# A change to a kernel

A Trainium2 kernel in Tile for eight cores. Each change is traced through the code before it is run; then its result is given, and at the end why.

## The inputs

From the reference program:

~~~python
kernel_name = 'mk_cond_resid_d1_seqx_r2_b8e4bc'
_drawn_inputs = setup_float32
def setup_float32(seed: int=0):
    np.random.seed(seed)
    _w = jnp.asarray
    def _rec_inputs():
        import jax
        import jax.numpy as jnp
        _rk = jax.random.key(0)
        x = 7.22e-05 + 1 * jax.random.normal(jax.random.fold_in(_rk, 1), (128, 128, 512), jnp.float32)
        _lenS = 128 - jax.random.randint(jax.random.fold_in(_rk, 7), (128,), 0, max(1, 128 // 4) + 1, jnp.int32)
        _lenS2 = 128 - jax.random.randint(jax.random.fold_in(_rk, 8), (128,), 0, max(1, 128 // 4) + 1, jnp.int32)
        cond_8 = jax.random.uniform(jax.random.fold_in(_rk, 11), (128, 8), jnp.float32, 0.0, 0.999837)
        return (x, cond_8)
    x, cond_8 = _rec_inputs()
    def _L0_cond_setup():
        import jax, jax.numpy as jnp
        import numpy as np
        key = jax.random.key(0)
        k1, k2, k3, k4, k5 = jax.random.split(key, 5)
        B, N, T, O, G = (32, 128, 512, 512, 8)
        x = jax.random.normal(k1, (B, N, T), dtype=jnp.float32)
        y = jax.random.uniform(k2, (B, G), dtype=jnp.float32)
        weight = jax.random.normal(k3, (G, O, T), dtype=jnp.float32) * (1.0 / np.sqrt(T))
        mask = jax.random.uniform(k4, (O, T), dtype=jnp.float32)
        bias = jax.random.normal(k5, (O,), dtype=jnp.float32)
        return {'x': x, 'y': y, 'weight': weight, 'mask': mask, 'bias': bias}
    _L0_cond_all = _L0_cond_setup()
    _L0_cond_in = {k: v for k, v in _L0_cond_all.items() if k in ('weight', 'mask', 'bias')}
    del _L0_cond_all
    return {'x': x, 'cond_8': cond_8, 'L0_cond_weight': _L0_cond_in['weight'], 'L0_cond_mask': _L0_cond_in['mask'], 'L0_cond_bias': _L0_cond_in['bias']}
def setup_float32(seed=0):
    import zlib
    import numpy as np
    out = dict(_drawn_inputs(seed))
    spreads = {}
    factors = {}
    for name, (base, spread) in spreads.items():
        noise = np.random.default_rng([zlib.crc32(name.encode()), seed]).standard_normal(out[name].shape)
        drawn = base * np.exp(spread * noise) if base else spread * noise
        out[name] = jnp.asarray(drawn.astype(out[name].dtype))
    for name, factor in factors.items():
        out[name] = (out[name] * factor).astype(out[name].dtype)
    return out
def setup_inputs():
    return {k: jnp.asarray(v).astype(jnp.bfloat16) for k, v in setup_float32(0).items()}
~~~

## The kernel

This version passes the check below.

~~~python
import numpy as np
import ml_dtypes
from concourse import mybir
from concourse.libnrt import get_dma_mask_from_physical
from concourse.replica_groups import CoreAddress, logical_to_physical_core_id
BF = mybir.dt.bfloat16
F32 = mybir.dt.float32
MULT = mybir.AluOpType.mult
ADD = mybir.AluOpType.add
PE, ACT, DVE, POOL, SP = (
    mybir.EngineType.PE,
    mybir.EngineType.Activation,
    mybir.EngineType.DVE,
    mybir.EngineType.Pool,
    mybir.EngineType.SP,
)
def input_shard_spec():
    return {
        "x": (("core_a", "core_b", "hbm"), None, None),
        "cond_8": (("core_a", "core_b", "hbm"), None),
    }
def _phys(arm, rank):
    return logical_to_physical_core_id(arm.logical - arm.logical % 8 + rank, arm.node_id_4)
def _consts():
    c = np.zeros((128, 144), np.float32)
    c[:, :128] = np.eye(128)
    for p in range(128):
        c[p, 128 + p // 8] = 1.0
    return c.astype(ml_dtypes.bfloat16)
def kernel(tc, ins, outs):
    nc = tc.nc
    x, y, w = ins["x"], ins["cond_8"], ins["L0_cond_weight"]
    mask, bias, out = ins["L0_cond_mask"], ins["L0_cond_bias"], outs[0]
    cdram = nc.inline_tensor(_consts(), name="consts")
    with (
        tc.sbuf_pool(name="keep", bufs=1) as keep,
        tc.sbuf_pool(name="wbp", bufs=6) as wbp,
        tc.psum_pool(name="pf", bufs=4) as pf,
        tc.psum_pool(name="po", bufs=3) as po,
        tc.psum_pool(name="pt", bufs=1) as pt,
    ):
        recv = keep.tile([128, 7, 8, 1024], BF, name="recv")
        cst = keep.tile([128, 144], BF, name="cst")
        ysb = keep.tile([16, 8], BF, name="ysb")
        brow = keep.tile([1, 512], BF, name="brow")
        ones = keep.tile([1, 128], BF, name="ones")
        yrep = keep.tile([16, 16, 8], BF, name="yrep")
        ybd = keep.tile([128, 16, 16], BF, name="ybd")
        bsb = keep.tile([128, 512], BF, name="bsb")
        xs = [[keep.tile([128, 4, 256], BF, name=f"x{u}{h}") for h in range(2)] for u in range(4)]
        xt = [keep.tile([128, 4, 4, 128], BF, name=f"xt{u}") for u in range(4)]
        wq = [keep.tile([128, 8, 512], BF, name=f"w{q}") for q in range(4)]
        mt = [keep.tile([128, 4, 128], BF, name=f"mt{q}") for q in range(4)]
        ident, delta = cst[:, :128], cst[:, 128:144]
        mraw = [xt[2][:, 0:2].rearrange("p (s w) b n -> p s w (b n)", w=1), xt[3][:, :, 2:4, :].rearrange("p (s w) b n -> p s w (b n)", w=2)]
        shared = [recv[:], wq[2][:], wq[3][:]]
        with (
            tc.manual_schedule(engines={PE, ACT, DVE, POOL, SP}),
            tc.collective(replica_groups=[list(range(8))], shared_outs=shared, sems=24) as cc,
        ):
            def load_x(u, b0=0, b1=4, queue=nc.sync):
                for h in range(2):
                    queue.dma_start(
                        out=xs[u][h][:, b0:b1, :],
                        in_=x[4 * u + b0 : 4 * u + b1, :, 256 * h : 256 * h + 256].rearrange("b n o -> n b o"),
                    )
            def load_m(h, queue=nc.sync):
                for s in range(2):
                    o = 256 * h + 128 * s
                    queue.dma_start(
                        out=mraw[h][:, s], in_=mask[o : o + 128, :].rearrange("p (w t) -> p w t", w=h + 1)
                    )
            def load_w(q, c0=0, c1=8, queue=nc.sync):
                queue.dma_start(
                    out=wq[q][:, c0:c1, :].rearrange("p c t -> p (c t)"),
                    in_=w[:, 128 * q : 128 * q + 128, :].rearrange("g (j c) t -> j g c t", c=8)[:, :, c0:c1, :]
                    .rearrange("j g c t -> j g (c t)"),
                )
            def push(arm, out_ap, in_ap, sem):
                root = _phys(arm, 0)
                cc.remote_dma(
                    out_ap,
                    in_ap,
                    remote_sem=sem,
                    pid=CoreAddress.from_physical(root).pnc,
                    routing_id=arm.pa.rid,
                    dma_engine_mask=get_dma_mask_from_physical(arm.pa.phys, root),
                )
            def engines(arm, rank):
                return bin(get_dma_mask_from_physical(_phys(arm, rank), _phys(arm, 0))).count("1")
            def weights():
                return wbp.tile([128, 4, 4, 128], BF, name="wb")
            def bank():
                return pf.tile([128, 512], F32, name="fp")
            nc.gpsimd.memset(ones[:], 1.0)
            nc.sync.dma_start(out=cst[:], in_=cdram[:])
            load_w(0, 0, 4)
            nc.sync.dma_start(out=ysb[:], in_=y[:])
            load_m(0)
            nc.sync.dma_start(out=brow[:], in_=bias[:].unsqueeze(0))
            load_x(0, 0, 2)
            load_w(0, 4, 8)
            load_w(1, 0, 6)
            load_w(1, 6, 8)
            load_x(0, 2, 4)
            load_x(1)
            load_x(2)
            zero = weights()
            nc.vector.memset(zero[:, 0], 0.0)
            wp = bank()
            for _ in range(9):
                nc.tensor.matmul(
                    wp[:],
                    zero[:, 0, 0, :],
                    zero[:, 0].rearrange("p b o -> p (b o)"),
                    start=True,
                    stop=True,
                    skip_group_check=True,
                )
            yp = po.tile([128, 512], F32, name="op")
            nc.vector.tensor_copy(yrep[:], ysb[:].unsqueeze(1).to_broadcast([16, 16, 8]))
            nc.tensor.matmul(
                yp[:, :16], yrep[:].rearrange("b j g -> b (j g)"), ident[:16, :16], start=True, stop=True
            )
            nc.vector.tensor_tensor(
                out=ybd[:],
                in0=yp[:, :16].unsqueeze(2).to_broadcast([128, 16, 16]),
                in1=delta.unsqueeze(1).to_broadcast([128, 16, 16]),
                op=MULT,
            )
            def mask_t(h):
                p = pt.tile([128, 1024], BF, name="tp")
                for s in range(2):
                    for t in range(4):
                        nc.tensor.transpose(
                            p[:, (4 * s + t) * 128 : (4 * s + t) * 128 + 128],
                            mraw[h][:, s, t * (h + 1) // 4, 128 * (t % (4 // (h + 1))) : 128 * (t % (4 // (h + 1))) + 128],
                            ident,
                        )
                for s in range(2):
                    nc.scalar.copy(mt[2 * h + s][:].rearrange("p t o -> p (t o)"), p[:, 512 * s : 512 * s + 512])
            def bias_rows():
                p = po.tile([128, 512], F32, name="op")
                nc.tensor.matmul(p[:], ones[:], brow[:], start=True, stop=True)
                nc.vector.tensor_copy(bsb[:], p[:])
            def x_t(u, pairs=(0, 1)):
                for pair in pairs:
                    p = pt.tile([128, 1024], BF, name="tp")
                    for t in range(4):
                        for bb in range(2):
                            nc.tensor.transpose(
                                p[:, (2 * t + bb) * 128 : (2 * t + bb) * 128 + 128],
                                xs[u][t // 2][:, 2 * pair + bb, 128 * (t % 2) : 128 * (t % 2) + 128],
                                ident,
                            )
                    nc.scalar.copy(
                        xt[u][:, :, 2 * pair : 2 * pair + 2, :],
                        p[:].rearrange("p (t b n) -> p t b n", t=4, b=2),
                    )
            def add_bias(u, h, b0=0, b1=4):
                nc.gpsimd.tensor_tensor(
                    out=xs[u][h][:, b0:b1, :],
                    in0=xs[u][h][:, b0:b1, :],
                    in1=bsb[:, 256 * h : 256 * h + 256].unsqueeze(1).to_broadcast([128, b1 - b0, 256]),
                    op=ADD,
                )
            def form_mm(p, u, q, t, c0=0, c1=8):
                pv = p[:].rearrange("p (b j c) -> p c b j", b=4, c=8)
                for c in range(c0, c1):
                    nc.tensor.matmul(
                        pv[:, c],
                        wq[q][:, c, 128 * t : 128 * t + 128],
                        ybd[:, 4 * u : 4 * u + 4, :],
                        start=True,
                        stop=True,
                        skip_group_check=True,
                    )
            def form_out(ps, wb, q, b0=0, b1=4, ts=(0, 1, 2, 3)):
                def parts(t):
                    return (
                        wb[:, t, b0:b1, :],
                        ps[t][:].rearrange("p (b o) -> p b o", b=4)[:, b0:b1, :],
                        mt[q][:, t, :].unsqueeze(1).to_broadcast([128, b1 - b0, 128]),
                    )
                for t in ts[1::2]:
                    dst, src, _ = parts(t)
                    nc.scalar.copy(dst, src)
                for t in ts[::2]:
                    dst, src, msk = parts(t)
                    nc.vector.tensor_tensor(out=dst, in0=src, in1=msk, op=MULT)
            def form_end(wb, q, b0=0, b1=4):
                nc.vector.tensor_tensor(
                    out=wb[:, 1::2, b0:b1, :],
                    in0=wb[:, 1::2, b0:b1, :],
                    in1=mt[q][:, 1::2, :].unsqueeze(2).to_broadcast([128, 2, b1 - b0, 128]),
                    op=MULT,
                )
            def main_mm(u, q, wb, b0=0, b1=4):
                p = po.tile([128, 512], F32, name="op")
                for b in range(b0, b1):
                    for i, t in enumerate((0, 2, 1, 3)):
                        nc.tensor.matmul(
                            p[:, 128 * b : 128 * b + 128],
                            xt[u][:, t, b, :],
                            wb[:, t, b, :],
                            start=i == 0,
                            stop=i == 3,
                            skip_group_check=True,
                        )
                return p
            def main_out(p, u, q, b0=0, b1=4):
                h, s = q // 2, q % 2
                xv = xs[u][h][:, b0:b1, 128 * s : 128 * s + 128]
                pv = p[:].rearrange("p (b o) -> p b o", b=4)[:, b0:b1, :]
                nc.vector.tensor_tensor(out=xv, in0=pv, in1=xv, op=ADD)
            def main(u, q, wb, b0=0, b1=4):
                main_out(main_mm(u, q, wb, b0, b1), u, q, b0, b1)
            slots = {}
            def ship(u, h, near=(0, 4), far=(0, 4)):
                i = len(slots)
                slots[i] = None
                k = 4 * h + u
                def slot(rank, span):
                    return recv[:, rank - 1, k, 256 * span[0] : 256 * span[1]]
                for arm in tc.SwitchCoreId([POOL, SP], n=128):
                    rank = arm.logical % 8
                    if rank:
                        span = far if rank > 3 else near
                        if span:
                            push(
                                arm,
                                slot(rank, span),
                                xs[u][h][:, span[0] : span[1], :].rearrange("n b o -> n (b o)"),
                                cc.sems[2 * i + (rank > 3)],
                            )
                        flat = [wq[q][:].rearrange("p c t -> p (c t)") for q in range(4)]
                        if i in (5, 6) and rank == 1:
                            push(arm, flat[i - 3], flat[i - 3], cc.sems[17 + i])
                        if i in (3, 5):
                            load_w(2 + i // 5, queue=nc.gpsimd)
                    else:
                        if i == 0:
                            cc.wait_entry_barrier(synchronizes=shared)
                        if i in (5, 6):
                            cc.wait_inc(cc.sems[17 + i], engines(arm, 1), acquire=[wq[i - 3][:]])
                        for j, (span, peers) in enumerate(((near, range(1, 4)), (far, range(4, 8)))):
                            if span:
                                cc.wait_inc(
                                    cc.sems[2 * i + j],
                                    sum(engines(arm, r) for r in peers),
                                    acquire=[slot(r, span) for r in peers],
                                )
                        for r in range(8):
                            span = far if r > 3 else near
                            if not span:
                                continue
                            b0, b1 = span
                            first = 16 * r + 4 * u
                            nc.sync.dma_start(
                                out=out[first + b0 : first + b1, :, 256 * h : 256 * h + 256].rearrange("b n o -> n b o"),
                                in_=slot(r, span).rearrange("n (b o) -> n b o", o=256) if r else xs[u][h][:, b0:b1, :],
                            )
            mask_t(0)
            wa, wc = weights(), weights()
            ps = [bank() for _ in range(4)]
            for t in range(4):
                form_mm(ps[t], 0, 0, t, 0, 4)
            bias_rows()
            x_t(0, (0,))
            add_bias(0, 0, 0, 2)
            for t in range(4):
                form_mm(ps[t], 0, 0, t, 4, 8)
            form_out(ps, wa, 0)
            wb = weights()
            ps1 = {t: bank() for t in (0, 1)}
            for t in (0, 1):
                form_mm(ps1[t], 1, 0, t)
            form_out(ps1, wb, 0, ts=(0, 1))
            form_end(wa, 0)
            ps = [bank() for _ in range(4)]
            for t in range(4):
                form_mm(ps[t], 0, 1, t, 0, 6)
            for t in range(4):
                form_mm(ps[t], 0, 1, t, 6, 8)
            form_out(ps, wc, 1, 0, 2)
            form_end(wc, 1, 0, 2)
            main(0, 0, wa, 0, 2)
            x_t(0, (1,))
            add_bias(0, 0, 2, 4)
            main(0, 1, wc, 0, 2)
            ship(0, 0, (0, 2), (0, 2))
            load_x(3, queue=nc.gpsimd)
            load_m(1, queue=nc.gpsimd)
            form_out(ps, wc, 1, 2, 4)
            form_end(wc, 1, 2, 4)
            main(0, 0, wa, 2, 4)
            x_t(1, (0,))
            add_bias(1, 0, 0, 2)
            main(0, 1, wc, 2, 4)
            ship(0, 0, (2, 4), (2, 4))
            def form_all(u, q):
                wb = weights()
                ps = [bank() for _ in range(4)]
                for t in range(4):
                    form_mm(ps[t], u, q, t)
                form_out(ps, wb, q)
                return wb
            ps1.update({t: bank() for t in (2, 3)})
            for t in (2, 3):
                form_mm(ps1[t], 1, 0, t)
            form_out(ps1, wb, 0, ts=(2, 3))
            form_end(wb, 0)
            x_t(1, (1,))
            add_bias(1, 0, 2, 4)
            for u in (1, 2, 3):
                if u > 1:
                    wb = form_all(u, 0)
                    form_end(wb, 0)
                    x_t(u, (1,))
                    add_bias(u, 0, 2, 4)
                wb1 = form_all(u, 1)
                form_end(wb1, 1)
                p0 = main_mm(u, 0, wb)
                if u == 3:
                    main_out(p0, u, 0)
                    main(u, 1, wb1)
                    ship(u, 0)
                    continue
                x_t(u + 1, (0,))
                add_bias(u + 1, 0, 0, 2)
                p1 = [main_mm(u, 1, wb1, b0, b0 + 2) for b0 in (0, 2)]
                for i in range(2):
                    main_out(p0, u, 0, 2 * i, 2 * i + 2)
                    main_out(p1[i], u, 1, 2 * i, 2 * i + 2)
                    ship(u, 0, (2 * i, 2 * i + 2), (0, 4) if i else None)
                if u == 2:
                    mask_t(1)
            prev = None
            for u in range(4):
                add_bias(u, 1)
                for q in (2, 3):
                    wb = form_all(u, q)
                    form_end(wb, q)
                    if prev:
                        main(*prev)
                        if prev[1] == 3:
                            ship(prev[0], 1)
                    prev = (u, q, wb)
            main(*prev)
            ship(3, 1)
~~~

## The check

Each version is built for the chip and then run in the instruction-level simulator with its race detector on. The run must end, and the outputs must be finite and agree with the reference within bounds. A version can fail by a data race, a semaphore race, a deadlock, NaN or inf, wrong values, a read of memory that it has not written, or a refusal by the build. The simulator fills memory that was never written with NaN and refuses most reads of bytes that still belong to an earlier tile. Tile gives a tile its slot at its first write; tiles of one tag take their slots in the order in which the code first writes them, while other ready work may be reordered; a deadlock over slots is found when the kernel is built.

## Change 1, to the kernel above

~~~diff
--- before.py
+++ after.py
@@ -56,7 +56,7 @@
         shared = [recv[:], wq[2][:], wq[3][:]]
         with (
             tc.manual_schedule(engines={PE, ACT, DVE, POOL, SP}),
-            tc.collective(replica_groups=[list(range(8))], shared_outs=shared, sems=24) as cc,
+            tc.collective(replica_groups=[list(range(8))], shared_outs=shared, sems=65) as cc,
         ):
             def load_x(u, b0=0, b1=4, queue=nc.sync):
                 for h in range(2):
@@ -216,49 +216,34 @@
             def main(u, q, wb, b0=0, b1=4):
                 main_out(main_mm(u, q, wb, b0, b1), u, q, b0, b1)
             slots = {}
-            def ship(u, h, near=(0, 4), far=(0, 4)):
+            def ship(u, h, b0=0, b1=4):
                 i = len(slots)
                 slots[i] = None
                 k = 4 * h + u
-                def slot(rank, span):
-                    return recv[:, rank - 1, k, 256 * span[0] : 256 * span[1]]
+                def slot(rank):
+                    return recv[:, rank - 1, k, 256 * b0 : 256 * b1]
                 for arm in tc.SwitchCoreId([POOL, SP], n=128):
                     rank = arm.logical % 8
                     if rank:
-                        span = far if rank > 3 else near
-                        if span:
-                            push(
-                                arm,
-                                slot(rank, span),
-                                xs[u][h][:, span[0] : span[1], :].rearrange("n b o -> n (b o)"),
-                                cc.sems[2 * i + (rank > 3)],
-                            )
+                        src = xs[u][h][:, b0:b1, :].rearrange("n b o -> n (b o)")
+                        push(arm, slot(rank), src, cc.sems[7 * i + rank - 1])
                         flat = [wq[q][:].rearrange("p c t -> p (c t)") for q in range(4)]
-                        if i in (5, 6) and rank == 1:
-                            push(arm, flat[i - 3], flat[i - 3], cc.sems[17 + i])
-                        if i in (3, 5):
-                            load_w(2 + i // 5, queue=nc.gpsimd)
+                        if i in (3, 4) and rank == 1:
+                            push(arm, flat[i - 1], flat[i - 1], cc.sems[65 - 5 + i])
+                        if i in (2, 3):
+                            load_w(i, queue=nc.gpsimd)
                     else:
                         if i == 0:
                             cc.wait_entry_barrier(synchronizes=shared)
-                        if i in (5, 6):
-                            cc.wait_inc(cc.sems[17 + i], engines(arm, 1), acquire=[wq[i - 3][:]])
-                        for j, (span, peers) in enumerate(((near, range(1, 4)), (far, range(4, 8)))):
-                            if span:
-                                cc.wait_inc(
-                                    cc.sems[2 * i + j],
-                                    sum(engines(arm, r) for r in peers),
-                                    acquire=[slot(r, span) for r in peers],
-                                )
-                        for r in range(8):
-                            span = far if r > 3 else near
-                            if not span:
-                                continue
-                            b0, b1 = span
+                        if i in (3, 4):
+                            cc.wait_inc(cc.sems[65 - 5 + i], engines(arm, 1), acquire=[wq[i - 1][:]])
+                        for r in range(1, 8):
+                            cc.wait_inc(cc.sems[7 * i + r - 1], engines(arm, r), acquire=[slot(r)])
+                        for r in ([0] * (1 - h) + [1, 2, 4, 3, 5, 6, 7] + [0] * h):
                             first = 16 * r + 4 * u
                             nc.sync.dma_start(
                                 out=out[first + b0 : first + b1, :, 256 * h : 256 * h + 256].rearrange("b n o -> n b o"),
-                                in_=slot(r, span).rearrange("n (b o) -> n b o", o=256) if r else xs[u][h][:, b0:b1, :],
+                                in_=slot(r).rearrange("n (b o) -> n b o", o=256) if r else xs[u][h][:, b0:b1, :],
                             )
             mask_t(0)
             wa, wc = weights(), weights()
@@ -288,16 +273,16 @@
             x_t(0, (1,))
             add_bias(0, 0, 2, 4)
             main(0, 1, wc, 0, 2)
-            ship(0, 0, (0, 2), (0, 2))
-            load_x(3, queue=nc.gpsimd)
-            load_m(1, queue=nc.gpsimd)
+            ship(0, 0, 0, 2)
             form_out(ps, wc, 1, 2, 4)
             form_end(wc, 1, 2, 4)
             main(0, 0, wa, 2, 4)
             x_t(1, (0,))
             add_bias(1, 0, 0, 2)
             main(0, 1, wc, 2, 4)
-            ship(0, 0, (2, 4), (2, 4))
+            ship(0, 0, 2, 4)
+            load_x(3, queue=nc.gpsimd)
+            load_m(1, queue=nc.gpsimd)
             def form_all(u, q):
                 wb = weights()
                 ps = [bank() for _ in range(4)]
@@ -321,18 +306,12 @@
                 wb1 = form_all(u, 1)
                 form_end(wb1, 1)
                 p0 = main_mm(u, 0, wb)
-                if u == 3:
-                    main_out(p0, u, 0)
-                    main(u, 1, wb1)
-                    ship(u, 0)
-                    continue
-                x_t(u + 1, (0,))
-                add_bias(u + 1, 0, 0, 2)
-                p1 = [main_mm(u, 1, wb1, b0, b0 + 2) for b0 in (0, 2)]
-                for i in range(2):
-                    main_out(p0, u, 0, 2 * i, 2 * i + 2)
-                    main_out(p1[i], u, 1, 2 * i, 2 * i + 2)
-                    ship(u, 0, (2 * i, 2 * i + 2), (0, 4) if i else None)
+                main_out(p0, u, 0)
+                if u < 3:
+                    x_t(u + 1, (0,))
+                    add_bias(u + 1, 0, 0, 2)
+                main(u, 1, wb1)
+                ship(u, 0)
                 if u == 2:
                     mask_t(1)
             prev = None
~~~

### Trace

1. The hunks, in order.
 - Hunk 1: `sems=24` becomes `sems=65`.
 - Hunk 2: `ship` takes one span `b0, b1` instead of `near`/`far`. There is one semaphore per ship and sender (`cc.sems[7 * i + rank - 1]`). The weight relay moves to `i in (3, 4)` with semaphores `65 - 5 + i`, and the loads of `wq[2]`, `wq[3]` move to `i in (2, 3)`. Rank 0 waits sender by sender and stores eight pieces.
 - Hunk 3: the two `ship(0, 0, ...)` calls take plain spans. `load_x(3)` and `load_m(1)` on `nc.gpsimd` move behind the second one; they touch `xs[3]` and `xt[3][:, :, 2:4]`.
 - Hunk 4: the split in the loop `for u in (1, 2, 3)` goes away. There is a whole `main_out(p0, u, 0)`, then `x_t(u + 1, (0,))` and `add_bias`, then `main(u, 1, wb1)` and one `ship(u, 0)`. It touches `po` tag `op`, `pt` tag `tp` and `xs`.

2. Ship count and semaphore indices. The calls are `ship(0, 0, 0, 2)` i=0, `ship(0, 0, 2, 4)` i=1, u=1 i=2, u=2 i=3, u=3 i=4, then the h=1 ships for u=0..3 with i=5..8. That is nine ships.
 The index `7 * i + rank - 1` runs over 0..6 at i=0, 28..34 at i=4 and 56..62 at i=8. The relay uses 65-5+3=63 and 65-5+4=64. The largest index is 64, in a list of 65, with no overlap.
 The chip has 256 semaphores per core by the Trainium skill's overview page. How many the runtime and the collective keep back is not printed, so 65 is only plausible from what is visible.

3. Can a wait be met by a different increment? Semaphore 7i+r-1 is written by one `push`, from rank r at ship i, and waited on once by `cc.wait_inc(cc.sems[7 * i + r - 1], engines(arm, r), acquire=[slot(r)])`.
 The amount is the popcount of the mask from rank r to rank 0, and `push` uses `get_dma_mask_from_physical(arm.pa.phys, root)`, the same pair of cores. The skill's DMA page warns about two DMAs in flight sharing one semaphore. Here each transfer has its own, where the old form summed three or four peers. The suspicion ends with a stricter arrangement than before.

4. Slots in `recv`. `slot(rank)` is `recv[:, rank - 1, k, 256 * b0 : 256 * b1]` with k=4h+u. At i=0 this is columns 0..511 of k=0, and at i=1 columns 512..1023 of k=0. At i=2 it is all 1024 of k=1, and at i=8 all of k=7. No byte is written twice.
 The source `xs[u][h][:, b0:b1, :]` flattens to 512 or 1024 contiguous elements, equal to the slot's shape. The sender and rank 0 both evaluate `slot` with the same `b0, b1`, which no loop rebinds any more.

5. Output coverage. For h=0 the list is `[0] + [1, 2, 4, 3, 5, 6, 7] + []`, and for h=1 it is the seven ranks and then 0. Each rank appears once. `first = 16 * r + 4 * u`, so r=7, u=3 gives rows 124..127. Columns are `256 * h` onward.
 For u=0, h=0 the halves cover batches 0..1 and 2..3. With r=0 the source is `xs[u][h]`, otherwise the slot seen as `[128, b, 256]`. All seven waits precede the first store in the arm, and each acquires its slot.

6. Weight relay. On ranks 1..7, i=2 runs `load_w(2, queue=nc.gpsimd)`. At i=3 rank 1 first pushes `flat[2]`, filled one ship earlier, and then `load_w(3)` runs. At i=4 rank 1 pushes `flat[3]`.
 Rank 0 acquires `wq[2]` at i=3 on semaphore 63 and `wq[3]` at i=4 on 64. The first use is `form_all(0, 2)`, after `ship(3, 0)` with i=4, so both tiles are filled on all ranks under those names.
 Does the push race the load at i=3? It reads `wq[2]` while the load writes `wq[3]`; these are different tiles. The read of `wq[2]` after its load is an ordinary tracked dependency. Nothing writes `wq[2]` or `wq[3]` again.

7. The moved loads. `load_x(3)` now follows i=1. The first reader of `xs[3]` is `x_t(3, (0,))` in trip u=2, later in program order. `load_m(1)` fills `xt[3][:, :, 2:4]`, and `mask_t(1)` reads it at the end of trip u=2.
 The other writers of `xt[3]` are `x_t(3, (0,))`, which touches only batches 0..1, and `x_t(3, (1,))` in trip u=3, after `mask_t(1)`. The mask is therefore whole when transposed.
 On rank 0 these loads may stand behind waits for peers, which delays but does not block, as step 9 shows.

8. The new loop, trip u=1. `wb` and `wb1` are formed, and `main_mm(1, 0, wb)` uses `xt[1]` with both pairs already written. `main_out(p0, 1, 0)` updates columns 0..127 of `xs[1][0]`, whose bias went in through `add_bias(1, 0, 0, 2)` and `add_bias(1, 0, 2, 4)`. Then `x_t(2, (0,))` precedes `add_bias(2, 0, 0, 2)`, so the transposes see raw x.
 `main(1, 1, wb1)` updates columns 128..255, and `ship(1, 0)` follows both updates.
 Trip u=2 adds `x_t(2, (1,))` and `add_bias(2, 0, 2, 4)` before `main_mm`. Trip u=3 skips the `u < 3` block, and its `xt[3]` pairs came from trips 2 and 3.
 Is anything shipped before its last write? `xs[u][0]` is not written after its ship, and the later `add_bias(u, 1)` writes `xs[u][1]`.

9. Slot and engine cycles. `p0` takes one `op` bank and `main` one more, against three buffers; the removed form held three. `main_out(p0)` on DVE needs matmuls already queued on PE and the earlier `add_bias` on `xs`.
 `tp` has one buffer. Each pair's ACT copy stands behind ACT copies whose PE work is earlier, so no cycle closes. `wb` allocations keep their order and count.
 Across cores, ranks 1..7 never wait on rank 0's ship arms in the printed lines. Rank 0's POOL or SP waits therefore end when the peers push. How senders honour the entry barrier is not printed, and `cc.wait_entry_barrier(synchronizes=shared)` at i=0 is unchanged.

10. PSUM accumulation. `main_mm` over b 0..3 starts each 128-column group and finishes it before the next begins. The PSUM page says a start clears written bits over the whole bank, and the finished groups accumulate no further. With whole spans this holds as it does for halves.

11. Weighing. No race, unfilled read or cycle follows from the lines. The riskiest new access is rank 1's push of `wq[2]` at i=3 with rank 0's later read, closed by `cc.wait_inc(cc.sems[65 - 5 + i], engines(arm, 1), acquire=[wq[i - 1][:]])` ahead of `form_all(0, 2)`. The remaining doubt is the budget for 65 semaphores. The forecast is that the version will pass.

Verdict before the run: it passes the check (chance of passing: 88 in 100).

### Result

The version passed the check.

## Why change 1 passed

A near version failed with a semaphore race:

~~~text
concourse.bass_interp.WorkerRaceCondition: Worker process crashed during simulation: 1 (exit code 1)
Worker 1 raised bass_rust.SemaphoreRace: SP (I-24557) waits for semaphore $101 collective_0_88 >= 16, which can be met by core 1 (I-358) (incremented it to 16) and also by core 1 (I-1244) (incremented it to 48): on hardware the wait may pass after either.
~~~

From that version to this one:

~~~diff
--- before.py
+++ after.py
@@ -57,5 +57,5 @@
         with (
             tc.manual_schedule(engines={PE, ACT, DVE, POOL, SP}),
-            tc.collective(replica_groups=[list(range(8))], shared_outs=shared, sems=9) as cc,
+            tc.collective(replica_groups=[list(range(8))], shared_outs=shared, sems=65) as cc,
         ):
             def load_x(u, b0=0, b1=4, queue=nc.sync):
@@ -227,8 +227,8 @@
                     if rank:
                         src = xs[u][h][:, b0:b1, :].rearrange("n b o -> n (b o)")
-                        push(arm, slot(rank), src, cc.sems[rank - 1])
+                        push(arm, slot(rank), src, cc.sems[7 * i + rank - 1])
                         flat = [wq[q][:].rearrange("p c t -> p (c t)") for q in range(4)]
                         if i in (3, 4) and rank == 1:
-                            push(arm, flat[i - 1], flat[i - 1], cc.sems[9 - 5 + i])
+                            push(arm, flat[i - 1], flat[i - 1], cc.sems[65 - 5 + i])
                         if i in (2, 3):
                             load_w(i, queue=nc.gpsimd)
@@ -237,7 +237,7 @@
                             cc.wait_entry_barrier(synchronizes=shared)
                         if i in (3, 4):
-                            cc.wait_inc(cc.sems[9 - 5 + i], engines(arm, 1), acquire=[wq[i - 1][:]])
+                            cc.wait_inc(cc.sems[65 - 5 + i], engines(arm, 1), acquire=[wq[i - 1][:]])
                         for r in range(1, 8):
-                            cc.wait_inc(cc.sems[r - 1], engines(arm, r), acquire=[slot(r)])
+                            cc.wait_inc(cc.sems[7 * i + r - 1], engines(arm, r), acquire=[slot(r)])
                         for r in ([0] * (1 - h) + [1, 2, 4, 3, 5, 6, 7] + [0] * h):
                             first = 16 * r + 4 * u
~~~

The place most easily broken is the completion count between a sender and rank 0. Ships 0 to 8 send from each rank nine times, and nothing printed orders two sends of one rank against rank 0's waits. The line that keeps it right is `push(arm, slot(rank), src, cc.sems[7 * i + rank - 1])`, with its partner `cc.wait_inc(cc.sems[7 * i + r - 1], engines(arm, r), acquire=[slot(r)])`: every semaphore gets one transfer and one announced count. Indices 0 to 62 serve the sends, and 63 and 64 the two weight relays.

The near version used `cc.sems[rank - 1]`, so all nine sends of a rank raised one semaphore. Its message shows a wait for 16 that core 1 can meet with one increment to 16 and also with a later one to 48; these are an earlier and a later ship of rank 1, since the relays there use `cc.sems[9 - 5 + i]`, indices 7 and 8, with one push each. The rule comes from the message: a wait must not be satisfiable by an increment that it does not count, unless that increment is ordered after the wait or after the increments that the wait counts. The Trainium skill's DMA page gives the hardware reason: engines finish independently, so a later transfer's early completions can fill the count of an earlier one whose data has not fully landed.

By default `cc.wait_inc` executes nothing by itself; later accesses to the acquired buffers wait. These are the stores that read `slot(r)`, each now on its own transfer, and rank 0's matmuls that read `wq[2]` and `wq[3]`, on the relays.

The trace in hindsight. Step 3 decided it: one push and one wait per index 7i+r-1, recounted as 0 to 62 with relays at 63 and 64. The run settles the doubt of steps 2 and 11 about 65 semaphores. The waits for peers that step 7 means in "On rank 0 these loads may stand behind waits for peers" cannot be the `cc.wait_inc` counts: `cc.wait_inc` holds no engine by default, and the loads do not touch the acquired slots. Step 9 is false in "Rank 0's POOL or SP waits": no Pool wait is executed for these counts; the SP stores carry those of the slots, and the PE reads of `wq[2]` and `wq[3]` those of the relays. Its conclusion of no cycle still stands. Step 9 also left the sender's side of the entry barrier open as not printed; the run passed with it.

To carry over. When a change re-indexes semaphores for repeated remote sends, list every increment that can reach each index and check that a wait can be met only by the transfer whose data it guards, unless every other increment is ordered after the wait or after the increments that the wait counts.
